# A change to a kernel

A Trainium2 kernel in Tile. Each change is traced through the code before it is run; then its result is given, and at the end why.

## The inputs

From the reference program:

~~~python
kernel_name = 'mk_sandwich_d1_jaxref_r8_52352d'
_drawn_inputs = setup_inputs
def setup_inputs(seed: int=0):
    np.random.seed(seed)
    _w = jnp.asarray
    def _L0_attn_setup():
        import jax, jax.numpy as jnp
        import numpy as np
        import math
        B, T, E = (2, 256, 256)
        G, QPG, D = (4, 4, 128)
        def sinusoidal_pe(t, d, dtype):
            pos = jnp.arange(t, dtype=jnp.float32)[:, None]
            i = jnp.arange(0, d, 2, dtype=jnp.float32)
            inv_freq = jnp.exp(-(jnp.log(10000.0) * i / d))
            ang = pos * inv_freq
            pe = jnp.zeros((t, d), dtype=jnp.float32)
            pe = pe.at[:, 0::2].set(jnp.sin(ang)).at[:, 1::2].set(jnp.cos(ang))
            return pe.astype(dtype)
        key = jax.random.key(seed)
        ks = jax.random.split(key, 6)
        s = lambda fan_in: 1.0 / math.sqrt(fan_in)
        return {'x': jax.random.normal(ks[0], (B, T, E), dtype=jnp.float32), 'wq': jax.random.uniform(ks[1], (E, G * QPG * D), jnp.float32, -s(E), s(E)), 'bq': jax.random.uniform(ks[2], (G * QPG * D,), jnp.float32, -s(E), s(E)), 'wkv': jax.random.uniform(ks[3], (E, 2 * G * D), jnp.float32, -s(E), s(E)), 'bkv': jax.random.uniform(ks[4], (2 * G * D,), jnp.float32, -s(E), s(E)), 'wo': jax.random.uniform(ks[5], (G * QPG * D, E), jnp.float32, -s(G * QPG * D), s(G * QPG * D))}
    _L0_attn_in = _L0_attn_setup()
    def _L0_ffn_setup():
        import jax, jax.numpy as jnp
        import numpy as np
        H = 256
        F = 176
        E = 64
        TOP_K = 6
        CAP = 64
        SCALE = 1.0
        F_SH = 2 * F
        B, S = (1, 256)
        key = jax.random.key(seed)
        ks = jax.random.split(key, 8)
        s = 0.02
        return {'hidden_states': jax.random.normal(ks[0], (B, S, H), jnp.float32), 'gate_w': jax.random.normal(ks[1], (E, H), jnp.float32) * s, 'w_gate': jax.random.normal(ks[2], (E, H, F), jnp.float32) * s, 'w_up': jax.random.normal(ks[3], (E, H, F), jnp.float32) * s, 'w_down': jax.random.normal(ks[4], (E, F, H), jnp.float32) * s, 'sh_gate': jax.random.normal(ks[5], (F_SH, H), jnp.float32) * s, 'sh_up': jax.random.normal(ks[6], (F_SH, H), jnp.float32) * s, 'sh_down': jax.random.normal(ks[7], (H, F_SH), jnp.float32) * s}
    _L0_ffn_in = _L0_ffn_setup()
    _d = {'L0_attn_x': _L0_attn_in['x'], 'L0_attn_wq': _L0_attn_in['wq'], 'L0_attn_bq': _L0_attn_in['bq'], 'L0_attn_wkv': _L0_attn_in['wkv'], 'L0_attn_bkv': _L0_attn_in['bkv'], 'L0_attn_wo': _L0_attn_in['wo'], 'L0_ffn_gate_w': _L0_ffn_in['gate_w'], 'L0_ffn_w_gate': _L0_ffn_in['w_gate'], 'L0_ffn_w_up': _L0_ffn_in['w_up'], 'L0_ffn_w_down': _L0_ffn_in['w_down'], 'L0_ffn_sh_gate': _L0_ffn_in['sh_gate'], 'L0_ffn_sh_up': _L0_ffn_in['sh_up'], 'L0_ffn_sh_down': _L0_ffn_in['sh_down']}
    _x0 = _d['L0_attn_x']
    _d['L0_attn_x'] = jax.random.normal(jax.random.fold_in(jax.random.key(seed), 1), (8, 512, 256), dtype=_x0.dtype)
    del _x0
    return _d
def setup_inputs(seed=0):
    import zlib
    import numpy as np
    out = dict(_drawn_inputs(seed))
    spreads = {}
    factors = {'L0_attn_bq': 2.822,
     'L0_ffn_gate_w': 3.506,
     'L0_ffn_w_gate': 2.861,
     'L0_ffn_w_up': 2.748,
     'L0_ffn_w_down': 2.758}
    for name, (base, spread) in spreads.items():
        noise = np.random.default_rng([zlib.crc32(name.encode()), seed]).standard_normal(out[name].shape)
        drawn = base * np.exp(spread * noise) if base else spread * noise
        out[name] = jnp.asarray(drawn.astype(out[name].dtype))
    for name, factor in factors.items():
        out[name] = (out[name] * factor).astype(out[name].dtype)
    return out
~~~

## The kernel

This version passes the check below.

~~~python
import itertools
import math
from contextlib import ExitStack
import concourse.bass as bass
import concourse.tile as tile
from concourse import mybir
from concourse._compat import with_exitstack
from concourse.bass import ds, ts
from concourse.masks import make_identity
F32 = mybir.dt.float32
U32 = mybir.dt.uint32
I32 = mybir.dt.int32
BF16 = mybir.dt.bfloat16
AF = mybir.ActivationFunctionType
ALU = mybir.AluOpType
AX = mybir.AxisListType
P = 128
B, T, E = 8, 512, 256
NT = B * T
NI = T // P
NC = E // P
G, QPG, D = 4, 4, 128
NH = G * QPG
NX, F, TOPK, CAP = 64, 176, 6, 64
FC = F // 2
NM = NX // 2
FSH = 2 * F
SH_CHUNKS = [(0, 128), (128, 128), (256, 96)]
EPS = 1e-5
NEG = -3.0e38
BIG = 3.0e38
ROW = E + NX
EARLY = 5
PARTS = [(0, EARLY * T), (EARLY * T, (B - EARLY) * T)]
@with_exitstack
def sandwich_kernel(ctx, tc, x, wq, bq_t, wkv, bk_t, bv, wo, gate_wt, w_gate, w_up, w_down,
                    sh_gate_t, sh_up_t, sh_down_t, pe_t, out):
    nc = tc.nc
    PSUM = bass.MemoryType.PSUM
    const = ctx.enter_context(tc.tile_pool(name="const", bufs=1))
    dram = ctx.enter_context(tc.tile_pool(name="dram", bufs=1, space=bass.MemoryType.DRAM))
    small = ctx.enter_context(tc.tile_pool(name="small", bufs=4))
    ps_s = ctx.enter_context(tc.tile_pool(name="ps_s", bufs=2, space=PSUM))
    ps_t = ctx.enter_context(tc.tile_pool(name="ps_t", bufs=2, space=PSUM))
    ps_m = ctx.enter_context(tc.tile_pool(name="ps_m", bufs=2, space=PSUM))
    ps_o = ctx.enter_context(tc.tile_pool(name="ps_o", bufs=1, space=PSUM))
    x1_d = dram.tile([NT, E], F32, tag="x1_d", name="x1_d")
    xgs_d = [dram.tile([rows + 1, ROW], F32, tag=f"xg{n}_d", name=f"xg{n}_d") for n, (_, rows) in enumerate(PARTS)]
    ys_d = [dram.tile([2 * (rows + CAP), E], F32, tag=f"y{n}_d", name=f"y{n}_d")
            for n, (_, rows) in enumerate(PARTS)]
    ident = const.tile([P, P], F32, tag="ident", name="ident")
    make_identity(nc, ident)
    mhalf = const.tile([P, NI], F32, tag="mhalf", name="mhalf")
    nc.gpsimd.memset(mhalf, -0.5)
    def norm_scales(src, n, name):
        st = small.tile([P, n, 6], F32, tag="st", name=f"st_{name}")
        mv = small.tile([P, n, 2], F32, tag="mv", name=f"mv_{name}")
        for i in range(n):
            nc.vector.bn_stats(st[:, i, :], src[:, i, :])
        for i in range(n):
            nc.vector.bn_aggr(mv[:, i, :], st[:, i, :])
        ve = small.tile([P, n], F32, tag="ve", name=f"ve_{name}")
        nc.vector.tensor_scalar_add(ve, mv[:, :, 1], EPS)
        rs = small.tile([P, n], F32, tag="rs", name=f"rs_{name}")
        nc.gpsimd.tensor_tensor(rs, ve, mhalf[:, :n], ALU.pow)
        return mv, rs
    def normalize(dst, src, mv, rs, i):
        nc.vector.tensor_scalar(dst, src, mv[:, i, 0:1], rs[:, i : i + 1], ALU.subtract, ALU.mult)
    flip = [0]
    def evacuate(dst, src):
        flip[0] ^= 1
        if flip[0]:
            nc.scalar.copy(dst, src)
        else:
            nc.vector.tensor_copy(dst, src)
    def transpose_rows(dst, rows, name):
        for c in range(NC):
            pt = ps_t.tile([P, T], F32, tag="t", name=f"pt_{name}_{c}")
            for i in range(NI):
                nc.tensor.transpose(pt[:, ts(i, P)], rows[:, i, ts(c, P)], ident)
            evacuate(dst[:, c, :], pt)
    with ExitStack() as part:
        def pool(name, bufs):
            return part.enter_context(tc.tile_pool(name=name, bufs=bufs))
        wpool = pool("weights", 1)
        p1 = pool("p1", 1)
        p2 = pool("p2", 2)
        p3 = pool("p3", 2)
        order = ExitStack()
        order.enter_context(tc.manual_schedule(engines={mybir.EngineType.PE}))
        def load(ap, shape, name):
            t = wpool.tile(shape, F32, tag=name, name=name)
            nc.sync.dma_start(out=t, in_=ap)
            return t
        def load_x(b):
            t = p2.tile([P, NI, E], F32, tag="x", name=f"x_{b}")
            nc.sync.dma_start(out=t, in_=x[ts(b, T), :].rearrange("(i p) e -> p i e", p=P))
            return t
        x_first = load_x(0)
        wkv_sb = load(wkv.rearrange("(c p) (g k d) -> p c g k d", p=P, g=G, k=2), [P, NC, G, 2, D], "wkv_sb")
        bk_sb = load(bk_t, [D, G], "bk_sb")
        bq_sb = load(bq_t, [D, NH], "bq_sb")
        pe_sb = load(pe_t, [D, T], "pe_sb")
        bv_sb = load(bv.partition_broadcast(P), [P, G * D], "bv_sb")
        wq_sb = load(wq.rearrange("(c p) n -> p c n", p=P), [P, NC, NH * D], "wq_sb")
        wo_sb = load(wo.rearrange("(h d) e -> d h e", d=D), [D, NH, E], "wo_sb")
        gw_sb = load(gate_wt.rearrange("(c p) n -> p c n", p=P), [P, NC, NX], "gw_sb")
        sg_sb = load(sh_gate_t.rearrange("(c p) n -> p c n", p=P), [P, NC, FSH], "sg_sb")
        su_sb = load(sh_up_t.rearrange("(c p) n -> p c n", p=P), [P, NC, FSH], "su_sb")
        sd_sb = wpool.tile([P, len(SH_CHUNKS), E], F32, tag="sd_sb", name="sd_sb")
        for n, (f0, fw) in enumerate(SH_CHUNKS):
            nc.sync.dma_start(out=sd_sb[:fw, n, :], in_=sh_down_t[ds(f0, fw), :])
        mask = wpool.tile([P, T], F32, tag="mask", name="mask")
        nc.gpsimd.memset(mask, 0.0)
        nc.gpsimd.affine_select(out=mask, in_=mask, pattern=[[-1, T]], compare_op=ALU.is_ge,
                                fill=NEG, base=T - P, channel_multiplier=1)
        identb = wpool.tile([P, P], BF16, tag="identb", name="identb")
        nc.vector.tensor_copy(identb, ident)
        keyrow = wpool.tile([P, T // 2], F32, tag="keyrow", name="keyrow")
        for half in range(2):
            nc.gpsimd.iota(keyrow[ts(half, NX), :], pattern=[[-1, T // 2]], base=NT - half * (T // 2),
                           channel_multiplier=0, allow_small_or_imprecise_dtypes=True)
        offs = wpool.tile([P, 2], F32, tag="offs", name="offs")
        own = wpool.tile([P, 1], F32, tag="own", name="own")
        for odd in range(2):
            for late, (first, rows) in enumerate(PARTS):
                nc.gpsimd.memset(offs[ts(odd, CAP), late : late + 1], float(NT - first + odd * (rows + CAP)))
            nc.gpsimd.iota(own[ts(odd, CAP), :], pattern=[[0, 1]], base=0, channel_multiplier=1,
                           allow_small_or_imprecise_dtypes=True)
        turn = wpool.tile([1, NM], F32, tag="turn", name="turn")
        nc.gpsimd.iota(turn, pattern=[[-1, NM]], base=NM, channel_multiplier=0,
                       allow_small_or_imprecise_dtypes=True)
        zero = wpool.tile([P, ROW], F32, tag="zero", name="zero")
        nc.gpsimd.memset(zero, 0.0)
        for y_d, xg_d, (_, rows) in zip(ys_d, xgs_d, PARTS):
            nc.sync.dma_start(out=xg_d[rows : rows + 1, :], in_=zero[0:1, :])
            nc.sync.dma_start(out=y_d[rows : rows + CAP, :], in_=zero[:CAP, :E])
            for r in range(rows + CAP, 2 * (rows + CAP), P):
                n = min(P, 2 * (rows + CAP) - r)
                nc.sync.dma_start(out=y_d[r : r + n, :], in_=zero[:n, :E])
        seqs = {}
        live = {}
        po = {}
        def prepare(b):
            s = seqs[b] = {"x": x_first if b == 0 else load_x(b), "kt": []}
            def rows():
                mv, rs = norm_scales(s["x"], NI, f"a{b}")
                s["xn"] = p1.tile([P, NI, E], F32, tag="xn", name=f"xn_{b}")
                for i in range(NI):
                    normalize(s["xn"][:, i, :], s["x"][:, i, :], mv, rs, i)
            def turn():
                s["xnt"] = p2.tile([P, NC, T], F32, tag="xnt", name=f"xnt_{b}")
                transpose_rows(s["xnt"], s["xn"], f"a{b}")
            def keys(g):
                pk = ps_m.tile([P, T], F32, tag="m", name=f"pk_{b}_{g}")
                for c in range(NC):
                    nc.tensor.matmul(pk, lhsT=wkv_sb[:, c, g, 0, :], rhs=s["xnt"][:, c, :],
                                     start=c == 0, stop=c == NC - 1)
                kt = p2.tile([D, T], F32, tag="kt", name=f"kt_{b}_{g}", bufs=6)
                nc.vector.scalar_tensor_tensor(kt, pk, bk_sb[:, g : g + 1], pe_sb, ALU.add, ALU.add)
                s["kt"].append(kt)
            def values(i):
                if i == 0:
                    s["v"] = p2.tile([P, NI, G * D], F32, tag="v", name=f"v_{b}")
                pv = ps_m.tile([P, G * D], F32, tag="m", name=f"pv_{b}_{i}")
                for c in range(NC):
                    nc.tensor.matmul(pv, lhsT=s["xnt"][:, c, ts(i, P)], rhs=wkv_sb[:, c, :, 1, :],
                                     start=c == 0, stop=c == NC - 1)
                nc.vector.tensor_add(s["v"][:, i, :], pv, bv_sb)
            yield rows
            yield turn
            for g in range(G):
                yield lambda g=g: keys(g)
            for i in range(NI):
                yield lambda i=i: values(i)
        def queries(k):
            b, h = divmod(k, NH)
            pq = ps_m.tile([P, T], F32, tag="m", name=f"pq_{k}")
            for c in range(NC):
                nc.tensor.matmul(pq, lhsT=wq_sb[:, c, ts(h, D)], rhs=seqs[b]["xnt"][:, c, :],
                                 start=c == 0, stop=c == NC - 1)
            qt = p2.tile([D, T], F32, tag="qt", name=f"qt_{k}")
            nc.vector.scalar_tensor_tensor(qt, pq, bq_sb[:, h : h + 1], pe_sb, ALU.add, ALU.add)
            live[k] = {"qt": qt, "e": []}
        def scores(k, i):
            b, h = divmod(k, NH)
            w, l = (i + 1) * P, live[k]
            if i == 0:
                l["least"] = small.tile([P, NI], F32, tag="least", name=f"least_{k}")
                l["total"] = small.tile([P, NI], F32, tag="total", name=f"total_{k}")
            psc = ps_s.tile([P, T], F32, tag="s", name=f"psc_{k}_{i}")
            nc.tensor.matmul(psc[:, :w], lhsT=l["qt"][:, ts(i, P)], rhs=seqs[b]["kt"][h // QPG][:, :w],
                             start=True, stop=True)
            e = p2.tile([P, w], F32, tag=f"e{i}", name=f"e_{k}_{i}")
            nc.vector.tensor_tensor_reduce(
                out=e, in0=psc[:, :w], in1=mask[:, T - w :], scale=-1.0 / math.sqrt(D), scalar=BIG,
                op0=ALU.add, op1=ALU.min, accum_out=l["least"][:, i : i + 1])
            nc.scalar.activation(e, e, AF.Exp, bias=l["least"][:, i : i + 1], scale=-1.0,
                                 accum_out=l["total"][:, i : i + 1])
            l["e"].append(e)
            if i == NI - 1:
                recip = small.tile([P, NI], F32, tag="recip", name=f"recip_{k}")
                nc.vector.reciprocal(recip, l["total"])
                for n, e in enumerate(l["e"]):
                    nc.gpsimd.tensor_scalar(e, e, recip[:, n : n + 1], 1.0, ALU.mult, ALU.mult)
        BANKS = [[0], [1, 3], [2]]
        AT = {0: 0, 1: T, 3: T + 3 * P, 2: 2 * T}
        def turned(k, n):
            l = live[k]
            if n == 0:
                l["et"] = p2.tile([P, 10 * P], F32, tag="et", name=f"et_{k}")
            pt = ps_t.tile([P, T], F32, tag="t", name=f"pe_{k}_{n}")
            at = 0
            for j in BANKS[n]:
                for i in range(j, NI):
                    nc.tensor.transpose(pt[:, at : at + P], l["e"][i][:, ts(j, P)], ident)
                    at += P
            first = AT[BANKS[n][0]]
            evacuate(l["et"][:, first : first + at], pt[:, :at])
        def mix(k):
            b, h = divmod(k, NH)
            l, g = live[k], h // QPG
            pav = ps_m.tile([P, T], F32, tag="m", name=f"pav_{k}")
            order = [j for bank in BANKS for j in bank]
            for j in order:
                nc.tensor.matmul(pav[:, j * P :], lhsT=seqs[b]["v"][:, j, ts(g, D)],
                                 rhs=l["et"][:, AT[j] : AT[j] + T - j * P],
                                 start=j == 0, stop=j == order[-1])
            l["ao"] = p2.tile([D, T], F32, tag="ao", name=f"ao_{k}", bufs=3)
            evacuate(l["ao"], pav)
        def project(k):
            b, h = divmod(k, NH)
            if h == 0:
                po[b] = [ps_o.tile([P, 2, E], F32, tag=f"o{n}", name=f"po_{b}_{n}") for n in range(2)]
            ao = live.pop(k)["ao"]
            for i in range(NI):
                nc.tensor.matmul(po[b][i // 2][:, i % 2, :], lhsT=ao[:, ts(i, P)], rhs=wo_sb[:, h, :],
                                 start=h == 0 and i % 2 == 0, stop=h == NH - 1, skip_group_check=True)
        def attended(b):
            xt, sums = seqs[b]["x"], po.pop(b)
            o = p1.tile([P, NI, E], F32, tag="o", name=f"o_{b}")
            for n in range(2):
                nc.scalar.copy(o[:, ts(n, 2), :], sums[n])
            yield
            mv, rs = norm_scales(o, NI, f"o{b}")
            yield
            for i in range(NI):
                normalize(o[:, i, :], o[:, i, :], mv, rs, i)
            for i in range(NI):
                nc.gpsimd.tensor_add(xt[:, i, :], xt[:, i, :], o[:, i, :])
            nc.sync.dma_start(out=x1_d[ts(b, T), :].rearrange("(i p) e -> p i e", p=P), in_=xt)
            yield
        keys = [None]
        def best(dst, src):
            for r in range(0, CAP, 8):
                nc.vector.max(dst[:, r : r + 8], src)
                if r + 8 < CAP:
                    nc.vector.match_replace(out=src, in_to_replace=dst[:, r : r + 8], in_values=src,
                                            imm_value=0.0)
                if r % 16 == 8:
                    yield
        def route(b, xg, xt2):
            pg = ps_m.tile([P, NI, NX], F32, tag="m", name=f"pg_{b}")
            for i in range(NI):
                for c in range(NC):
                    nc.tensor.matmul(pg[:, i, :], lhsT=xt2[:, c, ts(i, P)], rhs=gw_sb[:, c, :],
                                     start=c == 0, stop=c == NC - 1)
            yield
            most = small.tile([P, NI], F32, tag="most", name=f"most_{b}")
            nc.vector.tensor_reduce(most, pg, AX.X, ALU.max, negate=True)
            sc = p1.tile([P, NI, NX], F32, tag="sc", name=f"sc_{b}")
            total = small.tile([P, NI], F32, tag="gtotal", name=f"gtotal_{b}")
            for i in range(NI):
                nc.scalar.activation(sc[:, i, :], pg[:, i, :], AF.Exp, bias=most[:, i : i + 1],
                                     accum_out=total[:, i : i + 1])
            recip = small.tile([P, NI], F32, tag="grecip", name=f"grecip_{b}")
            nc.vector.reciprocal(recip, total)
            top = small.tile([P, NI, 8], F32, tag="top", name=f"top_{b}")
            left = p1.tile([P, NI, NX], F32, tag="left", name=f"left_{b}")
            for i in range(NI):
                s = xg[:, i, E:]
                nc.vector.tensor_scalar_mul(s, sc[:, i, :], recip[:, i : i + 1])
                nc.vector.max(top[:, i, :], s)
            nc.vector.memset(top[:, :, TOPK:], -1.0)
            for i in range(NI):
                nc.vector.match_replace(out=left[:, i, :], in_to_replace=top[:, i, :],
                                        in_values=xg[:, i, E:], imm_value=-2.0)
            chosen = p1.tile([P, NI, NX], BF16, tag="chosen", name=f"chosen_{b}")
            nc.vector.tensor_scalar(chosen, left, 0.0, None, ALU.is_lt)
            yield
            pc = ps_m.tile([P, 2, P], F32, tag="m", name=f"pc_{b}")
            for j in range(NI):
                nc.tensor.matmul(pc[ts(j // 2, NX), j % 2, :], lhsT=chosen[:, j, :], rhs=identb,
                                 start=True, stop=True)
            if b == 0:
                keys[0] = p2.tile([P, CAP + T // 2], F32, tag="keys", name="keys_0")
                nc.gpsimd.memset(keys[0][:, :CAP], 0.0)
            now = keys[0]
            nc.vector.scalar_tensor_tensor(now[:, CAP:], keyrow, float(-b * T), pc.rearrange("p j t -> p (j t)"),
                                           ALU.add, ALU.mult)
            keys[0] = p2.tile([P, CAP + T // 2], F32, tag="keys", name=f"keys_{b + 1}")
            yield from best(keys[0][:, :CAP], now)
        def tables(late):
            name = "late" if late else "early"
            pm = ps_m.tile([NX, CAP], F32, tag="m", name=f"pm_{name}")
            nc.tensor.matmul(pm, lhsT=ident[:, NX:], rhs=keys[0][:, :CAP], start=True, stop=True)
            both = p1.tile([NX, 2 * CAP], F32, tag="both", name=f"both_{name}")
            nc.vector.tensor_copy(both[:, :CAP], keys[0][:NX, :CAP])
            nc.vector.tensor_copy(both[:, CAP:], pm)
            first = p1.tile([NX, CAP], F32, tag="first", name=f"first_{name}")
            yield from best(first, both)
            if late:
                nc.vector.scalar_tensor_tensor(first, first, float(PARTS[1][1]), first, ALU.is_le, ALU.mult)
            pk = ps_m.tile([P, NM], F32, tag="m", name=f"pslot_{name}")
            cols = ident[:NX, :NX].rearrange("p (m k) -> p k m", k=2)
            for odd in range(2):
                nc.tensor.matmul(pk[ts(odd, CAP), :], lhsT=first, rhs=cols[:, odd, :], start=True, stop=True)
            rows = PARTS[late][1]
            none = p1.tile([P, NM], F32, tag="none", name=f"none_{name}")
            nc.vector.tensor_scalar(none, pk, 0.0, own, ALU.is_equal, ALU.mult)
            row = p1.tile([P, NM], F32, tag="row", name=f"row_{name}")
            nc.vector.tensor_scalar(row, pk, 0.0, float(rows - (NT - PARTS[late][0])), ALU.is_equal, ALU.mult)
            nc.vector.tensor_sub(row, row, pk)
            idx = p1.tile([P, NM, 2], U32, tag=f"idx_{name}", name=f"idx_{name}")
            nc.vector.tensor_scalar_add(idx[:, :, 0], row, float(NT - PARTS[late][0]))
            nc.vector.scalar_tensor_tensor(idx[:, :, 1], row, offs[:, late : late + 1], none, ALU.add, ALU.add)
            table[name] = idx
            if late:
                has = p1.tile([NX, 1], F32, tag="has", name="has")
                nc.vector.tensor_reduce(has, first, AX.X, ALU.max)
                ph = ps_m.tile([1, NX], F32, tag="m", name="ph")
                nc.tensor.matmul(ph, lhsT=has, rhs=ident[:NX, :NX], start=True, stop=True)
                any_ = p1.tile([1, NM], F32, tag="any", name="any")
                nc.vector.tensor_reduce(any_, ph.rearrange("o (m k) -> o m k", k=2), AX.X, ALU.max)
                nc.vector.tensor_scalar(any_, any_, 0.0, None, ALU.is_gt)
                lst = p1.tile([1, 1 + NM], F32, tag="lst", name="lst")
                nc.vector.tensor_reduce(lst[:, 0:1], any_, AX.X, ALU.add)
                nc.vector.tensor_mul(any_, any_, turn)
                for r in range(0, NM, 8):
                    nc.vector.max(lst[:, 1 + r : 9 + r], any_)
                    if r + 8 < NM:
                        nc.vector.match_replace(out=any_, in_to_replace=lst[:, 1 + r : 9 + r], in_values=any_,
                                                imm_value=0.0)
                work = table["work"] = p1.tile([1, 1 + NM], I32, tag="work", name="work")
                nc.vector.tensor_copy(work[:, 0:1], lst[:, 0:1])
                nc.vector.tensor_scalar(work[:, 1:], lst[:, 1:], -1.0, float(NM), ALU.mult, ALU.add)
        table, pairs = {}, {}
        def start_pair(m, key, name):
            l = pairs[key] = {"m": m, "late": name == "late"}
            l["wgu"] = p3.tile([P, 2, 2, 2, F], F32, tag="wgu", name=f"wgu_{key}")
            for k, w in enumerate((w_gate, w_up)):
                nc.sync.dma_start(out=l["wgu"][:, :, k, :, :].rearrange("p e c f -> p e (c f)"),
                                  in_=w[ds(m * 2, 2)].rearrange("e (p c) f -> p e (c f)", p=P))
            l["wd"] = p3.tile([FC, 2, 2, E], F32, tag="wd", name=f"wd_{key}")
            nc.sync.dma_start(out=l["wd"].rearrange("p e c h -> p e (c h)"),
                              in_=w_down[ds(m * 2, 2)].rearrange("e (p c) h -> p e (c h)", p=FC))
            if l["late"]:
                at = p3.tile([P, 1, 2], U32, tag="at", name=f"at_{key}")
                nc.vector.tensor_copy(at, table[name][:, ds(m, 1), :])
                l["gi"], l["si"] = at[:, 0, 0:1], at[:, 0, 1:2]
            else:
                l["gi"], l["si"] = table[name][:, m, 0:1], table[name][:, m, 1:2]
            l["gx"] = p3.tile([P, ROW], F32, tag="gx", name=f"gx_{key}", bufs=4)
            nc.gpsimd.indirect_dma_start(
                out=l["gx"], out_offset=None, in_=xgs_d[l["late"]][:, :],
                in_offset=bass.IndirectOffsetOnAxis(ap=l["gi"], axis=0))
        def turn_rows(key):
            l = pairs[key]
            pt = ps_t.tile([P, 2, P], F32, tag="t", name=f"ptx_{key}")
            rows = l["gx"][:, :E].rearrange("s (p c) -> s c p", c=2)
            for c in range(2):
                nc.tensor.transpose(pt[:, c, :], rows[:, c, :], ident)
            l["gxt"] = p3.tile([P, 2, P], F32, tag="gxt", name=f"gxt_{key}")
            evacuate(l["gxt"], pt)
        def gate_up(key):
            l = pairs[key]
            pgu = ps_m.tile([P, 2, F], F32, tag="m", name=f"pgu_{key}")
            for c in range(2):
                for e in range(2):
                    nc.tensor.matmul(pgu[ts(e, CAP)], lhsT=l["gxt"][:, c, ts(e, CAP)],
                                     rhs=l["wgu"][:, e, :, c, :], start=c == 0, stop=c == 1)
            l["hid"] = p3.tile([P, F], F32, tag="xhid", name=f"hid_{key}")
            nc.scalar.activation(l["hid"], pgu[:, 0, :], AF.Tanh, scale=0.5)
            nc.vector.scalar_tensor_tensor(l["hid"], l["hid"], 1.0, pgu[:, 0, :], ALU.add, ALU.mult)
            nc.vector.tensor_mul(l["hid"], l["hid"], pgu[:, 1, :])
        def turn_hidden(key):
            l = pairs[key]
            pt = ps_t.tile([P, 2, P], F32, tag="t", name=f"pth_{key}")
            cols = l["hid"].rearrange("s (p c) -> s c p", c=2)
            for c in range(2):
                nc.tensor.transpose(pt[:FC, c, :], cols[:, c, :], ident)
            l["ht"] = p3.tile([FC, 2, P], F32, tag="ht", name=f"ht_{key}")
            evacuate(l["ht"], pt[:FC])
        def down(key):
            l = pairs.pop(key)
            pd = ps_m.tile([P, E], F32, tag="m", name=f"pd_{key}")
            for c in range(2):
                for e in range(2):
                    nc.tensor.matmul(pd[ts(e, CAP), :], lhsT=l["ht"][:, c, ts(e, CAP)],
                                     rhs=l["wd"][:, e, c, :], start=c == 0, stop=c == 1)
            dd = p3.tile([P, E], F32, tag="dd", name=f"dd_{key}")
            for e in range(2):
                rows = slice(e * CAP, (e + 1) * CAP)
                nc.vector.tensor_scalar(dd[rows, :], pd[rows, :], l["gx"][rows, ds(l["m"] * 2 + (E + e), 1)],
                                        0.5, ALU.mult, ALU.mult)
            nc.gpsimd.indirect_dma_start(
                out=ys_d[l["late"]][:, :],
                out_offset=bass.IndirectOffsetOnAxis(ap=l["si"], axis=0),
                in_=dd, in_offset=None, compute_op=ALU.add)
        def experts():
            yield from tables(False)
            yield
            for m in range(NM + 4):
                for behind_, step in ((4, down), (3, turn_hidden), (2, gate_up), (1, turn_rows)):
                    if 0 <= m - behind_ < NM:
                        step(m - behind_)
                if m < NM:
                    start_pair(m, m, "early")
                yield
        def finish(b, x1=None):
            first, rows = PARTS[b >= EARLY]
            y_d = ys_d[b >= EARLY]
            ys = p2.tile([P, 2, NI, E], F32, tag="v", name=f"ys_{b}")
            for k in range(2):
                nc.sync.dma_start(out=ys[:, k], in_=y_d[ds(k * (rows + CAP) + b * T - first, T), :]
                                  .rearrange("(i p) e -> p i e", p=P))
            if x1 is None:
                x1 = residual(b)
            yield
            y = ys[:, 0]
            for i in range(NI):
                nc.gpsimd.tensor_add(y[:, i, :], y[:, i, :], ys[:, 1, i, :])
            mv, rs = norm_scales(y, NI, f"y{b}")
            yield
            for i in range(NI):
                normalize(y[:, i, :], y[:, i, :], mv, rs, i)
            for i in range(NI):
                nc.gpsimd.tensor_add(x1[:, i, :], x1[:, i, :], y[:, i, :])
            nc.sync.dma_start(out=out[ts(b, T), :].rearrange("(i p) e -> p i e", p=P), in_=x1)
            yield
        def residual(b):
            x1 = p1.tile([P, NI, E], F32, tag="xn", name=f"x1_{b}")
            nc.sync.dma_start(out=x1, in_=x1_d[ts(b, T), :].rearrange("(i p) e -> p i e", p=P))
            return x1
        def shared(b, xt2):
            hid = p1.tile([P, len(SH_CHUNKS), T], F32, tag="hid", name=f"hid_{b}")
            for n, (f0, fw) in enumerate(SH_CHUNKS):
                pgu = []
                for w_sb, name in ((sg_sb, "psg"), (su_sb, "psu")):
                    pp = ps_m.tile([P, T], F32, tag="m", name=f"{name}_{b}_{n}")
                    for c in range(NC):
                        nc.tensor.matmul(pp[:fw, :], lhsT=w_sb[:, c, ds(f0, fw)], rhs=xt2[:, c, :],
                                         start=c == 0, stop=c == NC - 1)
                    pgu.append(pp)
                gs = p2.tile([P, T], F32, tag="gs", name=f"gs_{b}_{n}")
                nc.scalar.activation(gs[:fw, :], pgu[0][:fw, :], AF.Tanh, scale=0.5)
                nc.vector.scalar_tensor_tensor(gs[:fw, :], gs[:fw, :], 1.0, pgu[0][:fw, :], ALU.add, ALU.mult)
                nc.vector.tensor_mul(hid[:fw, n, :], pgu[1][:fw, :], gs[:fw, :])
                yield
            y = p1.tile([P, NI, E], F32, tag="y", name=f"y_{b}")
            for i in range(NI):
                py = ps_m.tile([P, E], F32, tag="m", name=f"py_{b}_{i}")
                for n, (f0, fw) in enumerate(SH_CHUNKS):
                    nc.tensor.matmul(py, lhsT=hid[:fw, n, ts(i, P)], rhs=sd_sb[:fw, n, :],
                                     start=n == 0, stop=n == len(SH_CHUNKS) - 1)
                nc.scalar.mul(y[:, i, :], py, 0.5)
            nc.sync.dma_start(out=ys_d[b >= EARLY][ds(b * T - PARTS[b >= EARLY][0], T), :].rearrange("(i p) e -> p i e", p=P), in_=y)
        def feed_forward(b, xt):
            mv, rs = norm_scales(xt, NI, f"f{b}")
            yield
            xg = p1.tile([P, NI, ROW], F32, tag="xg", name=f"xg_{b}")
            for i in range(NI):
                normalize(xg[:, i, :E], xt[:, i, :], mv, rs, i)
            yield
            xt2 = p1.tile([P, NC, T], F32, tag="xt2", name=f"xt2_{b}")
            transpose_rows(xt2, xg, f"f{b}")
            yield
            yield from route(b, xg, xt2)
            nc.sync.dma_start(out=xgs_d[b >= EARLY][ds(b * T - PARTS[b >= EARLY][0], T), :].rearrange("(i p) e -> p i e", p=P), in_=xg)
            yield from shared(b, xt2)
        def after(b):
            yield from attended(b)
            yield from feed_forward(b, seqs[b]["x"])
        def finish_early():
            for b in range(EARLY):
                yield from finish(b)
        for u in prepare(0):
            u()
        queries(0)
        behind, ahead = iter(()), iter(())
        routed = itertools.chain(experts(), finish_early())
        NK = B * NH
        for k in range(NK + 2):
            b, s = divmod(k, NH)
            if s == 3 and b + 1 < B:
                ahead = prepare(b + 1)
            if k < NK:
                scores(k, 0)
                scores(k, 1)
            if k + 1 < NK:
                queries(k + 1)
            if k < NK:
                scores(k, 2)
            if 0 <= k - 1 < NK:
                turned(k - 1, 0)
            if k < NK:
                scores(k, 3)
            if 0 <= k - 1 < NK:
                turned(k - 1, 1)
                turned(k - 1, 2)
            if s >= 2:
                next(behind, None)
                if s in (9, 10):
                    next(behind, None)
            if 0 <= k - 2 < NK:
                project(k - 2)
                if s == 1:
                    behind = after(b - 1)
                    next(behind, None)
            if 0 <= k - 1 < NK:
                mix(k - 1)
            if k >= EARLY * NH + 12:
                for _ in range(2 if s % 2 else 1):
                    next(routed, None)
            if 4 <= s:
                u = next(ahead, None)
                if u:
                    u()
        for _ in behind:
            pass
        for _ in routed:
            pass
        for _ in tables(True):
            pass
        order.close()
        first = residual(EARLY)
        work = table["work"]
        n = nc.values_load(work[0:1, 0:1], min_val=0, max_val=NM)
        with tc.For_i(0, n, 1) as i:
            m = nc.values_load(work[0:1, ds(i + 1, 1)], min_val=0, max_val=NM - 1)
            start_pair(m, "late", "late")
            turn_rows("late")
            gate_up("late")
            turn_hidden("late")
            down("late")
        rest = [finish(b, first if b == EARLY else seqs[b]["x"]) for b in range(EARLY, B)]
        for _ in range(3):
            for u in rest:
                next(u, None)
def _positions():
    import numpy as np
    f = np.float32
    inv = np.exp(-(np.log(f(10000.0)) * np.arange(0, D, 2, dtype=f) / f(D))).astype(f)
    ang = np.arange(T, dtype=f)[:, None] * inv
    pe = np.zeros((T, D), f)
    pe[:, 0::2], pe[:, 1::2] = np.sin(ang), np.cos(ang)
    return pe.T
def kernel(**inputs):
    import numpy as np
    import concourse.bacc as bacc
    from concourse.bass_utils import run_bass_kernel_spmd
    a = {k: np.asarray(v) for k, v in inputs.items()}
    bkv = a["L0_attn_bkv"].reshape(G, 2, D)
    ins = {
        "x": a["L0_attn_x"].reshape(NT, E),
        "wq": a["L0_attn_wq"],
        "bq_t": a["L0_attn_bq"].reshape(NH, D).T,
        "wkv": a["L0_attn_wkv"],
        "bk_t": bkv[:, 0].T,
        "bv": bkv[:, 1].reshape(G * D),
        "wo": a["L0_attn_wo"],
        "gate_wt": a["L0_ffn_gate_w"].T,
        "w_gate": a["L0_ffn_w_gate"],
        "w_up": a["L0_ffn_w_up"],
        "w_down": a["L0_ffn_w_down"],
        "sh_gate_t": a["L0_ffn_sh_gate"].T,
        "sh_up_t": a["L0_ffn_sh_up"].T,
        "sh_down_t": a["L0_ffn_sh_down"].T,
        "pe_t": _positions(),
    }
    nc = bacc.Bacc("TRN2", target_bir_lowering=False, num_devices=1)
    arrays, args = {}, []
    for name, v in ins.items():
        v = np.ascontiguousarray(v)
        arrays[f"in_{name}"] = v
        args.append(nc.dram_tensor(f"in_{name}", v.shape, mybir.dt.from_np(v.dtype), kind="ExternalInput").ap())
    args.append(nc.dram_tensor("out_dram", (NT, E), F32, kind="ExternalOutput").ap())
    with tile.TileContext(nc) as tc:
        sandwich_kernel(tc, *args)
    r = run_bass_kernel_spmd(nc, [arrays], core_ids=[0])
    return r.results[0]["out_dram"].reshape(B, T, E)
~~~

## The check

Each version is built for the chip and then run in the instruction-level simulator with its race detector on. The run must end, and the outputs must be finite and agree with the reference within bounds. A version can fail by a data race, a semaphore race, a deadlock, NaN or inf, wrong values, a read of memory that it has not written, or a refusal by the build. The simulator fills memory that was never written with NaN and refuses most reads of bytes that still belong to an earlier tile. Tile gives a tile its slot at its first write; tiles of one tag take their slots in the order in which the code first writes them, while other ready work may be reordered; a deadlock over slots is found when the kernel is built.

## Change 1, to the kernel above

~~~diff
--- before.py
+++ after.py
@@ -66,19 +66,16 @@
         return mv, rs
     def normalize(dst, src, mv, rs, i):
         nc.vector.tensor_scalar(dst, src, mv[:, i, 0:1], rs[:, i : i + 1], ALU.subtract, ALU.mult)
-    flip = [0]
-    def evacuate(dst, src):
-        flip[0] ^= 1
-        if flip[0]:
-            nc.scalar.copy(dst, src)
-        else:
-            nc.vector.tensor_copy(dst, src)
+    def on_act(dst, src):
+        nc.scalar.copy(dst, src)
+    def on_dve(dst, src):
+        nc.vector.tensor_copy(dst, src)
     def transpose_rows(dst, rows, name):
         for c in range(NC):
             pt = ps_t.tile([P, T], F32, tag="t", name=f"pt_{name}_{c}")
             for i in range(NI):
                 nc.tensor.transpose(pt[:, ts(i, P)], rows[:, i, ts(c, P)], ident)
-            evacuate(dst[:, c, :], pt)
+            (on_act, on_dve)[c](dst[:, c, :], pt)
     with ExitStack() as part:
         def pool(name, bufs):
             return part.enter_context(tc.tile_pool(name=name, bufs=bufs))
@@ -86,8 +83,9 @@
         p1 = pool("p1", 1)
         p2 = pool("p2", 2)
         p3 = pool("p3", 2)
+        ET = mybir.EngineType
         order = ExitStack()
-        order.enter_context(tc.manual_schedule(engines={mybir.EngineType.PE}))
+        order.enter_context(tc.manual_schedule(engines={ET.PE, ET.DVE, ET.Activation, ET.Pool}))
         def load(ap, shape, name):
             t = wpool.tile(shape, F32, tag=name, name=name)
             nc.sync.dma_start(out=t, in_=ap)
@@ -198,11 +196,12 @@
             nc.scalar.activation(e, e, AF.Exp, bias=l["least"][:, i : i + 1], scale=-1.0,
                                  accum_out=l["total"][:, i : i + 1])
             l["e"].append(e)
-            if i == NI - 1:
-                recip = small.tile([P, NI], F32, tag="recip", name=f"recip_{k}")
-                nc.vector.reciprocal(recip, l["total"])
-                for n, e in enumerate(l["e"]):
-                    nc.gpsimd.tensor_scalar(e, e, recip[:, n : n + 1], 1.0, ALU.mult, ALU.mult)
+        def weigh(k):
+            l = live[k]
+            recip = small.tile([P, NI], F32, tag="recip", name=f"recip_{k}")
+            nc.vector.reciprocal(recip, l["total"])
+            for n, e in enumerate(l["e"]):
+                nc.gpsimd.tensor_scalar(e, e, recip[:, n : n + 1], 1.0, ALU.mult, ALU.mult)
         BANKS = [[0], [1, 3], [2]]
         AT = {0: 0, 1: T, 3: T + 3 * P, 2: 2 * T}
         def turned(k, n):
@@ -216,7 +215,7 @@
                     nc.tensor.transpose(pt[:, at : at + P], l["e"][i][:, ts(j, P)], ident)
                     at += P
             first = AT[BANKS[n][0]]
-            evacuate(l["et"][:, first : first + at], pt[:, :at])
+            (on_act, on_dve, on_act)[n](l["et"][:, first : first + at], pt[:, :at])
         def mix(k):
             b, h = divmod(k, NH)
             l, g = live[k], h // QPG
@@ -227,7 +226,7 @@
                                  rhs=l["et"][:, AT[j] : AT[j] + T - j * P],
                                  start=j == 0, stop=j == order[-1])
             l["ao"] = p2.tile([D, T], F32, tag="ao", name=f"ao_{k}", bufs=3)
-            evacuate(l["ao"], pav)
+            on_dve(l["ao"], pav)
         def project(k):
             b, h = divmod(k, NH)
             if h == 0:
@@ -236,20 +235,6 @@
             for i in range(NI):
                 nc.tensor.matmul(po[b][i // 2][:, i % 2, :], lhsT=ao[:, ts(i, P)], rhs=wo_sb[:, h, :],
                                  start=h == 0 and i % 2 == 0, stop=h == NH - 1, skip_group_check=True)
-        def attended(b):
-            xt, sums = seqs[b]["x"], po.pop(b)
-            o = p1.tile([P, NI, E], F32, tag="o", name=f"o_{b}")
-            for n in range(2):
-                nc.scalar.copy(o[:, ts(n, 2), :], sums[n])
-            yield
-            mv, rs = norm_scales(o, NI, f"o{b}")
-            yield
-            for i in range(NI):
-                normalize(o[:, i, :], o[:, i, :], mv, rs, i)
-            for i in range(NI):
-                nc.gpsimd.tensor_add(xt[:, i, :], xt[:, i, :], o[:, i, :])
-            nc.sync.dma_start(out=x1_d[ts(b, T), :].rearrange("(i p) e -> p i e", p=P), in_=xt)
-            yield
         keys = [None]
         def best(dst, src):
             for r in range(0, CAP, 8):
@@ -257,15 +242,13 @@
                 if r + 8 < CAP:
                     nc.vector.match_replace(out=src, in_to_replace=dst[:, r : r + 8], in_values=src,
                                             imm_value=0.0)
-                if r % 16 == 8:
-                    yield
+                yield
         def route(b, xg, xt2):
             pg = ps_m.tile([P, NI, NX], F32, tag="m", name=f"pg_{b}")
             for i in range(NI):
                 for c in range(NC):
                     nc.tensor.matmul(pg[:, i, :], lhsT=xt2[:, c, ts(i, P)], rhs=gw_sb[:, c, :],
                                      start=c == 0, stop=c == NC - 1)
-            yield
             most = small.tile([P, NI], F32, tag="most", name=f"most_{b}")
             nc.vector.tensor_reduce(most, pg, AX.X, ALU.max, negate=True)
             sc = p1.tile([P, NI, NX], F32, tag="sc", name=f"sc_{b}")
@@ -273,6 +256,7 @@
             for i in range(NI):
                 nc.scalar.activation(sc[:, i, :], pg[:, i, :], AF.Exp, bias=most[:, i : i + 1],
                                      accum_out=total[:, i : i + 1])
+            yield
             recip = small.tile([P, NI], F32, tag="grecip", name=f"grecip_{b}")
             nc.vector.reciprocal(recip, total)
             top = small.tile([P, NI, 8], F32, tag="top", name=f"top_{b}")
@@ -281,12 +265,15 @@
                 s = xg[:, i, E:]
                 nc.vector.tensor_scalar_mul(s, sc[:, i, :], recip[:, i : i + 1])
                 nc.vector.max(top[:, i, :], s)
+            yield
             nc.vector.memset(top[:, :, TOPK:], -1.0)
             for i in range(NI):
                 nc.vector.match_replace(out=left[:, i, :], in_to_replace=top[:, i, :],
                                         in_values=xg[:, i, E:], imm_value=-2.0)
             chosen = p1.tile([P, NI, NX], BF16, tag="chosen", name=f"chosen_{b}")
             nc.vector.tensor_scalar(chosen, left, 0.0, None, ALU.is_lt)
+            nc.sync.dma_start(out=xgs_d[b >= EARLY][ds(b * T - PARTS[b >= EARLY][0], T), :]
+                              .rearrange("(i p) e -> p i e", p=P), in_=xg)
             yield
             pc = ps_m.tile([P, 2, P], F32, tag="m", name=f"pc_{b}")
             for j in range(NI):
@@ -299,6 +286,7 @@
             nc.vector.scalar_tensor_tensor(now[:, CAP:], keyrow, float(-b * T), pc.rearrange("p j t -> p (j t)"),
                                            ALU.add, ALU.mult)
             keys[0] = p2.tile([P, CAP + T // 2], F32, tag="keys", name=f"keys_{b + 1}")
+            yield
             yield from best(keys[0][:, :CAP], now)
         def tables(late):
             name = "late" if late else "early"
@@ -308,7 +296,10 @@
             nc.vector.tensor_copy(both[:, :CAP], keys[0][:NX, :CAP])
             nc.vector.tensor_copy(both[:, CAP:], pm)
             first = p1.tile([NX, CAP], F32, tag="first", name=f"first_{name}")
-            yield from best(first, both)
+            yield
+            for n, _ in enumerate(best(first, both)):
+                if n % 2:
+                    yield
             if late:
                 nc.vector.scalar_tensor_tensor(first, first, float(PARTS[1][1]), first, ALU.is_le, ALU.mult)
             pk = ps_m.tile([P, NM], F32, tag="m", name=f"pslot_{name}")
@@ -371,7 +362,7 @@
             for c in range(2):
                 nc.tensor.transpose(pt[:, c, :], rows[:, c, :], ident)
             l["gxt"] = p3.tile([P, 2, P], F32, tag="gxt", name=f"gxt_{key}")
-            evacuate(l["gxt"], pt)
+            on_dve(l["gxt"], pt)
         def gate_up(key):
             l = pairs[key]
             pgu = ps_m.tile([P, 2, F], F32, tag="m", name=f"pgu_{key}")
@@ -381,8 +372,12 @@
                                      rhs=l["wgu"][:, e, :, c, :], start=c == 0, stop=c == 1)
             l["hid"] = p3.tile([P, F], F32, tag="xhid", name=f"hid_{key}")
             nc.scalar.activation(l["hid"], pgu[:, 0, :], AF.Tanh, scale=0.5)
+            l["pgu"] = pgu
+        def gate_up_hidden(key):
+            l = pairs[key]
+            pgu = l.pop("pgu")
             nc.vector.scalar_tensor_tensor(l["hid"], l["hid"], 1.0, pgu[:, 0, :], ALU.add, ALU.mult)
-            nc.vector.tensor_mul(l["hid"], l["hid"], pgu[:, 1, :])
+            nc.vector.scalar_tensor_tensor(l["hid"], l["hid"], 0.5, pgu[:, 1, :], ALU.mult, ALU.mult)
         def turn_hidden(key):
             l = pairs[key]
             pt = ps_t.tile([P, 2, P], F32, tag="t", name=f"pth_{key}")
@@ -390,7 +385,7 @@
             for c in range(2):
                 nc.tensor.transpose(pt[:FC, c, :], cols[:, c, :], ident)
             l["ht"] = p3.tile([FC, 2, P], F32, tag="ht", name=f"ht_{key}")
-            evacuate(l["ht"], pt[:FC])
+            on_dve(l["ht"], pt[:FC])
         def down(key):
             l = pairs.pop(key)
             pd = ps_m.tile([P, E], F32, tag="m", name=f"pd_{key}")
@@ -401,8 +396,7 @@
             dd = p3.tile([P, E], F32, tag="dd", name=f"dd_{key}")
             for e in range(2):
                 rows = slice(e * CAP, (e + 1) * CAP)
-                nc.vector.tensor_scalar(dd[rows, :], pd[rows, :], l["gx"][rows, ds(l["m"] * 2 + (E + e), 1)],
-                                        0.5, ALU.mult, ALU.mult)
+                nc.scalar.mul(dd[rows, :], pd[rows, :], l["gx"][rows, ds(l["m"] * 2 + (E + e), 1)])
             nc.gpsimd.indirect_dma_start(
                 out=ys_d[l["late"]][:, :],
                 out_offset=bass.IndirectOffsetOnAxis(ap=l["si"], axis=0),
@@ -416,6 +410,9 @@
                         step(m - behind_)
                 if m < NM:
                     start_pair(m, m, "early")
+                yield
+                if 0 <= m - 2 < NM:
+                    gate_up_hidden(m - 2)
                 yield
         def finish(b, x1=None):
             first, rows = PARTS[b >= EARLY]
@@ -454,8 +451,9 @@
                     pgu.append(pp)
                 gs = p2.tile([P, T], F32, tag="gs", name=f"gs_{b}_{n}")
                 nc.scalar.activation(gs[:fw, :], pgu[0][:fw, :], AF.Tanh, scale=0.5)
+                yield
                 nc.vector.scalar_tensor_tensor(gs[:fw, :], gs[:fw, :], 1.0, pgu[0][:fw, :], ALU.add, ALU.mult)
-                nc.vector.tensor_mul(hid[:fw, n, :], pgu[1][:fw, :], gs[:fw, :])
+                nc.vector.scalar_tensor_tensor(hid[:fw, n, :], gs[:fw, :], 0.5, pgu[1][:fw, :], ALU.mult, ALU.mult)
                 yield
             y = p1.tile([P, NI, E], F32, tag="y", name=f"y_{b}")
             for i in range(NI):
@@ -463,10 +461,29 @@
                 for n, (f0, fw) in enumerate(SH_CHUNKS):
                     nc.tensor.matmul(py, lhsT=hid[:fw, n, ts(i, P)], rhs=sd_sb[:fw, n, :],
                                      start=n == 0, stop=n == len(SH_CHUNKS) - 1)
-                nc.scalar.mul(y[:, i, :], py, 0.5)
-            nc.sync.dma_start(out=ys_d[b >= EARLY][ds(b * T - PARTS[b >= EARLY][0], T), :].rearrange("(i p) e -> p i e", p=P), in_=y)
-        def feed_forward(b, xt):
+                on_act(y[:, i, :], py)
+            nc.sync.dma_start(out=ys_d[b >= EARLY][ds(b * T - PARTS[b >= EARLY][0], T), :]
+                              .rearrange("(i p) e -> p i e", p=P), in_=y)
+            yield
+        def feed_forward(b):
+            xt, sums = seqs[b]["x"], po.pop(b)
+            o = p1.tile([P, NI, E], F32, tag="o", name=f"o_{b}")
+            for n in range(2):
+                nc.scalar.copy(o[:, ts(n, 2), :], sums[n])
+            yield
+            yield
+            mv, rs = norm_scales(o, NI, f"o{b}")
+            yield
+            yield
+            for i in range(NI):
+                normalize(o[:, i, :], o[:, i, :], mv, rs, i)
+            for i in range(NI):
+                nc.gpsimd.tensor_add(xt[:, i, :], xt[:, i, :], o[:, i, :])
+            nc.sync.dma_start(out=x1_d[ts(b, T), :].rearrange("(i p) e -> p i e", p=P), in_=xt)
+            yield
+            yield
             mv, rs = norm_scales(xt, NI, f"f{b}")
+            yield
             yield
             xg = p1.tile([P, NI, ROW], F32, tag="xg", name=f"xg_{b}")
             for i in range(NI):
@@ -475,12 +492,41 @@
             xt2 = p1.tile([P, NC, T], F32, tag="xt2", name=f"xt2_{b}")
             transpose_rows(xt2, xg, f"f{b}")
             yield
-            yield from route(b, xg, xt2)
-            nc.sync.dma_start(out=xgs_d[b >= EARLY][ds(b * T - PARTS[b >= EARLY][0], T), :].rearrange("(i p) e -> p i e", p=P), in_=xg)
-            yield from shared(b, xt2)
-        def after(b):
-            yield from attended(b)
-            yield from feed_forward(b, seqs[b]["x"])
+            yield
+            r, f = route(b, xg, xt2), shared(b, xt2)
+            next(r)
+            yield
+            yield
+            next(f)
+            yield
+            next(f)
+            next(r)
+            yield
+            next(f)
+            yield
+            next(f)
+            next(r)
+            yield
+            next(r)
+            yield
+            for _ in range(2):
+                next(r)
+            yield
+            next(f)
+            yield
+            next(f)
+            for _ in range(2):
+                next(r)
+            yield
+            next(f)
+            yield
+            for _ in range(2):
+                next(r)
+            yield
+            yield
+            for _ in range(2):
+                next(r)
+            yield
         def finish_early():
             for b in range(EARLY):
                 yield from finish(b)
@@ -489,6 +535,7 @@
         queries(0)
         behind, ahead = iter(()), iter(())
         routed = itertools.chain(experts(), finish_early())
+        twice = False
         NK = B * NH
         for k in range(NK + 2):
             b, s = divmod(k, NH)
@@ -497,6 +544,8 @@
             if k < NK:
                 scores(k, 0)
                 scores(k, 1)
+            if twice:
+                next(routed, None)
             if k + 1 < NK:
                 queries(k + 1)
             if k < NK:
@@ -508,24 +557,29 @@
             if 0 <= k - 1 < NK:
                 turned(k - 1, 1)
                 turned(k - 1, 2)
-            if s >= 2:
-                next(behind, None)
-                if s in (9, 10):
-                    next(behind, None)
+            if k < NK:
+                weigh(k)
+            next(behind, None)
+            active = k >= EARLY * NH + 14
+            if active:
+                next(routed, None)
             if 0 <= k - 2 < NK:
                 project(k - 2)
-                if s == 1:
-                    behind = after(b - 1)
-                    next(behind, None)
+            if s == 1:
+                behind = feed_forward(b - 1) if b else iter(())
+            next(behind, None)
+            if active:
+                next(routed, None)
             if 0 <= k - 1 < NK:
                 mix(k - 1)
-            if k >= EARLY * NH + 12:
-                for _ in range(2 if s % 2 else 1):
-                    next(routed, None)
-            if 4 <= s:
-                u = next(ahead, None)
-                if u:
-                    u()
+            u = next(ahead, None) if 4 <= s else None
+            if u:
+                u()
+            twice = active and not u and k > EARLY * NH + NH
+            if twice:
+                next(routed, None)
+        order.close()
+        order.enter_context(tc.manual_schedule(engines={ET.PE}))
         for _ in behind:
             pass
         for _ in routed:
@@ -541,6 +595,7 @@
             start_pair(m, "late", "late")
             turn_rows("late")
             gate_up("late")
+            gate_up_hidden("late")
             turn_hidden("late")
             down("late")
         rest = [finish(b, first if b == EARLY else seqs[b]["x"]) for b in range(EARLY, B)]
~~~

### Trace

1. Hunks in order.
- `evacuate` becomes `on_act` / `on_dve`. `transpose_rows` picks by `c`, which is 0 or 1 (NC = 2).
- `manual_schedule` covers PE, DVE, Activation and Pool instead of PE alone.
- The reciprocal and the four Pool multiplies of `scores(k, 3)` move to `weigh(k)`.
- `turned` uses act, dve, act. `mix` uses dve for `ao`.
- `attended` is folded into `feed_forward(b)`.
- `best` yields every 8 columns. `route` gets new yield points and the `xgs_d` store moves in after `chosen`. `tables` yields once, then on every second step of `best`.
- `gxt` and `ht` go to DVE. `gate_up` is split, so tile `pgu` (pool `ps_m`, tag "m") stays live until `gate_up_hidden`. The factor 0.5 moves there from `down`, and `dd` is written by ScalarE.
- `experts` yields twice per m.
- `shared` yields between the tanh and the DVE products, and the 0.5 moves into `hid`.
- `feed_forward` interleaves `r` and `f` by hand.
- The main loop has two `next(behind)` and two `next(routed)` per k, plus a further pair under `twice`. `order` is closed and reopened with PE only.
- The late loop calls `gate_up_hidden`.

2. Arithmetic of the moved 0.5. The routed path had hid = (tanh+1)·g·u and then ·weight·0.5. Now hid carries 0.5 and `nc.scalar.mul(dd[rows, :], pd[rows, :], l["gx"][...])` multiplies by the weight. The shared path moves 0.5 from `nc.scalar.mul(y, py, 0.5)` to `hid`. Both products are unchanged. ScalarE may read PSUM and take a [P,1] scale. `scalar_tensor_tensor(l["hid"], l["hid"], 0.5, pgu[:, 1, :], ...)` has one PSUM input. All legal.

3. Do the generators stop short? `r` yields after exp, after top, after chosen, after keys, then 8 times in `best`: 12. The hand-written calls on `r` number 1+1+1+1+2+2+2+2 = 12, so none raises StopIteration, and the eighth `max` runs before its yield. `f` yields 2·3+1 = 7 and is called 7 times. Balanced.

4. Is the `xgs_d` store early? `xg[:, i, E:]` is last written by `tensor_scalar_mul` in the segment before, and `xg[:, i, :E]` by `normalize`. `match_replace` writes `left`, not `xg`. The content is complete at the store.

5. Where does each `feed_forward` segment land? Call the first `next(behind)` of an iteration X (after `weigh`) and the second Y (after `project`). The generator is made at s = 1 just before Y, so segment 1 (the `o` copies) is Y at s=1. Odd segments are then Y and even ones X. By the yields: 2 empty, 3 `norm_scales(o)`, 4 empty, 5 normalize and add, 6 empty, 7 `norm_scales(xt)`, 8 empty, 9 `xg`, 10 transposes (X, s=6), 11 empty, 12 `next(r)` (X, s=7), 13 empty, 14 `next(f)` (X, s=8), 15 `next(f)` and `next(r)` (Y, s=8), 16 `next(f)` (X, s=9), 17 (Y, s=9), 20 `next(f)` (X, s=11), 21 (Y, s=11).

6. What does segment 14 hold? In `shared`, the first `next(f)` allocates `psg` and `psu`, both `ps_m.tile(..., tag="m")`, runs their matmuls and the tanh, then meets the new `yield`. `psg` is still to be read by the first `scalar_tensor_tensor`, `psu` by the second. Both reads are in segment 15. `ps_m` has `bufs=2`, so both slots of tag "m" are held from X to Y.

7. What runs between X and Y? `if active: next(routed, None)` and `project(k - 2)`. `project` writes `ps_o` only. For k < 94 `routed` is idle, so batches b−1 = 0..4 (k up to 93) meet nothing here. The first overlap is `feed_forward(5)`, made at k=97, with segment 14 at k = 6·16+8 = 104.

8. Which `routed` step comes at k=104? `tables(False)` yields 1, then at n=1,3,5,7: 5 in all. The `yield` after it makes 6. So m's first half is call 7+2m and its second half call 8+2m. Calls made: k=94,95,96 give 6. k=97: 7, 8, then 9 (`twice`, since u is None). k=98: 10, 11, 12, 13. k=99: 14 to 17. k=100: 18, 19, 20, with u present (prepare(7)), so no extra. k=101: 21, 22; k=102: 23, 24; k=103: 25, 26; k=104: call 27, which is m=10's first half.

9. Is parity a fault on its own for `pgu`? First halves are always the odd calls, either the one before `project` or the one after `u`. The matching even call comes after `project` and Y, or after `scores(k,0)` and `scores(k,1)`, which use `ps_s`. No `mix` or `queries` falls in between, so the split of `gate_up` alone is safe there.

10. Call 27 in order: `down(6)`, `turn_hidden(7)`, `gate_up(8)`, `turn_rows(9)`, `start_pair(10)`.
- `down(6)`: `pd = ps_m.tile([P, E], F32, tag="m", ...)`, first written by a PE matmul. Both slots belong to `psg_5_0` and `psu_5_0`, so it waits for segment 15's DVE products.
- `turn_hidden(7)`: PE transposes `hid_7`, then `on_dve(l["ht"], pt[:FC])` on DVE.
- Segment 15 then emits `nc.vector.scalar_tensor_tensor(gs...)` and the write of `hid[:fw, n, :]`.

11. Could DVE run the products ahead of the `ht_7` copy? `manual_schedule(engines={ET.PE, ET.DVE, ...})` is still open here (`order.close()` comes after the loop), so DVE keeps code order, and the Trainium skill's VectorE page set describes its queue as one in-order queue. The copy of `ht_7` stands first. It waits for the PE transpose of `hid_7`, which in PE's code order stands behind the `pd_6` matmuls. Those wait for the slot that the DVE products release. The cycle is: pd_6 matmul → DVE product of `psg_5_0`/`psu_5_0` → DVE copy `ht_7` → PE transpose `hid_7` → pd_6 matmul. No timing opens it. In the passing version DVE order was free and the products directly followed the tanh.

12. Does another release free a slot? `psg` and `psu` are first written in code order before `pd`, so any earlier `pq` or `pav` must already have given up its slot to them. With two buffers nothing else is left. The same cycle would recur at s=9 and s=11.

13. Remaining places. In `weigh(k)`, `scores(k, 3)` precedes it and `turned(k, ...)` comes an iteration later, so `e` is weighed before use. In the tail, any `gate_up_hidden` still pending would be driven by `for _ in routed`. The late loop calls `gate_up_hidden` before `turn_hidden`. These hold.

14. Weighing: the values look right, and the ordering cycle of step 11 is certain on every schedule given the enforced order. It should be met first, as a slot deadlock found while the kernel is built.

Verdict before the run: it deadlocks (chance of passing: 4 in 100).

### Result

The version deadlocked.

~~~text
DeadlockException: Deadlock detected!
Tile x_2_1625 (needed by I-1626, InstDMACopy from kernel.py::95) is waiting for a slot of tag 'x' of pool 'p2' (bufs=2); all of that tag's slots are held by x_0_101, x_1_536.
Tile wgu_2_7617 (needed by I-7618, InstDMACopy from kernel.py::343) is waiting for a slot of tag 'wgu' of pool 'p3' (bufs=2); all of that tag's slots are held by wgu_0_7518, wgu_1_7546.
Tile wd_2_7620 (needed by I-7621, InstDMACopy from kernel.py::346) is waiting for a slot of tag 'wd' of pool 'p3' (bufs=2); all of that tag's slots are held by wd_0_7521, wd_1_7549.
Tile psc_21_2_1663 (needed by I-1664, InstMatmult from kernel.py::190) is waiting for a slot of tag 's' of pool 'ps_s' (bufs=2); all of that tag's slots are held by psc_21_0_1648, psc_21_1_1653.
If the tiles on a line above must be live at the same time, raise bufs= for their tag or give some of them another tag.
  line 643, in kernel: with tile.TileContext(nc) as tc:
~~~

## Trying a fix

DVE's code order is at fault. At k=20 `u` runs `prepare(2)`: `x_2` is loaded and `norm_scales` reads it on DVE. Its load needs the slot of `x_0`, whose last reader, `normalize` into `xg_0`, is segment 9, the Y call at k=21. DVE may not pass the waiting statistics, so neither that `normalize` nor the reductions of `psc_21_0` and `psc_21_1` run, and `psc_21_2` waits. The `wgu` and `wd` lines are prefetches held up behind. Adding DVE to `manual_schedule` closed the cycle. The load must follow segment 9: units at s=5 to 14 still precede their uses. The cycle of step 11 is separate and later: first expert halves fall on odd calls, some of them between X and Y. One more `yield` puts them on even calls.

~~~diff
--- before.py
+++ after.py
@@ -405,4 +405,5 @@
             yield from tables(False)
             yield
+            yield
             for m in range(NM + 4):
                 for behind_, step in ((4, down), (3, turn_hidden), (2, gate_up), (1, turn_rows)):
@@ -573,5 +574,5 @@
             if 0 <= k - 1 < NK:
                 mix(k - 1)
-            u = next(ahead, None) if 4 <= s else None
+            u = next(ahead, None) if 5 <= s else None
             if u:
                 u()
~~~

With the load at s=5, every reader of the old `x` precedes it in code. First expert halves now follow Y or `scores(k, 1)`. Only `gate_up_hidden` lies between X and Y; it asks for no slot, and a `psu` waiting for `pgu` is released by it. Units end at s=14, before `scores` or `mix` need them, and no buffer grows. The remaining risk is an unseen ordering cycle, or the late loop's ScalarE scale at a register offset. Chance of passing: 80 in 100.

The patched version passed the check.

The run confirms that the two edits together build and pass; the patched version was not run on a chip. The patch cures the slot cycle for the check and keeps the engine ordering. It gives up one iteration of lead for each `x` load. Dropping two empty yields before `xg` is another place to try; by the step count it puts `xg` at s=4, before the load, but it was not run. The added `yield` was not tested alone. "Only `gate_up_hidden` lies between X and Y" is false: `project` and `finish_early` steps also do.

## Why change 1 failed

With DVE ordered by the code, the last DVE reader of a slot's old tile has to stand before the first DVE instruction that needs the new tile. The rule follows from `manual_schedule` with `ET.DVE` and from the build's refusal. Before the change only PE was ordered, so DVE could run the old tile's readers while the new load waited.

On a chip. The build stops while the instructions are being ordered, so no program exists and nothing reaches a chip.

The trace in hindsight. The outcome was forecast rightly, but from a wrong cause. Steps 10 and 11 decided it with a `ps_m` cycle at k=104.

Step 14 is false where it says "It should be met first": the build stopped more than 80 iterations earlier. Step 5 gives the segments that place `xg` at s=5, yet no step compared that with the first step of `prepare` at s=4. Step 13, on the "Remaining places", left `load_x` out.

The `ps_m` cycle recounts correctly from the code, but no run showed it. The patched version lacks it: the added `yield` moves the first expert halves to even calls, none of which lies between X and Y.

To carry over. When a change puts DVE into program order, check for each tag whose slots are reused that the last DVE reader of the tile that gives up its slot is issued before the first DVE instruction that needs the new tile, starting from the earliest iteration that reuses a slot.
